# A change to a kernel

A Trainium2 kernel in Tile. Each change is traced through the code before it is run; then its result is given, and at the end why.

## The inputs

From the reference program:

~~~python
kernel_name = 'mk_decoder_preln_d1_seqx_r8_2adb53'
~~~

The reference program's inputs, by name, type and shape:

~~~text
x: float32 [32, 64, 512]
ctx_4096: float32 [32, 64, 512]
pos_BxS2: int32 [32, 64]
mask_BxSxS2_ik0: int32 [32, 64, 64]
L0_attn_in_proj_w: float32 [512, 2048]
L0_attn_conv_w: float32 [1024, 4]
L0_attn_conv_b: float32 [1024]
L0_attn_x_proj_w: float32 [64, 1024]
L0_attn_dt_proj_w: float32 [1024, 32]
L0_attn_dt_bias: float32 [1024]
L0_attn_A_log: float32 [1024, 16]
L0_attn_D_param: float32 [1024]
L0_attn_out_proj_w: float32 [512, 1024]
L0_attn_dt_ln_w: float32 [32]
L0_attn_B_ln_w: float32 [16]
L0_attn_C_ln_w: float32 [16]
L0_xattn_Wq: float32 [512, 4096]
L0_xattn_Wk: float32 [512, 1024]
L0_xattn_Wv: float32 [512, 1024]
L0_xattn_Wo: float32 [4096, 512]
L0_ffn_A_w: float32 [512, 512]
L0_ffn_B_w: float32 [512, 512]
L0_ffn_Wq_w: float32 [16, 512]
L0_ffn_keys: float32 [64, 16]
~~~

## The kernel

This version passes the check below. Parts that the changes do not touch are left out, as marked.

~~~python
import math
from contextlib import ExitStack
import concourse.bass as bass
import concourse.tile as tile
from concourse import mybir
from concourse.masks import make_identity
from concourse._compat import with_exitstack
F32 = mybir.dt.float32
F32R = mybir.dt.float32r
I32 = mybir.dt.int32
AF = mybir.ActivationFunctionType
ALU = mybir.AluOpType
AX = mybir.AxisListType
PSUM = bass.MemoryType.PSUM
DRAM = bass.MemoryType.DRAM
P = 128
NB = 32
S = 64
D = 512
T = NB * S
DIN = 1024
NST = 16
DTR = 32
KT = D // P
CH = DIN // P
HEADS = 32
KVH = 8
HD = 128
NEXP = 64
RANK = 8
LOGSET = "natural_log_exp_and_others"
GM = 256
NBM = GM // S
NTM = GM // P
NBLK = GM // 32
NE = 5
LAG = 2
LAG_O = 1
NSTK = 3
NSM = (0, 2)
NWO = 7
PRE = (0, 0, 2, 0)
POST = (1, 3, 2, 3)
NKV = (2, 2, 2, 2)
KVA = 5
LQ = 2
LO = 4
ORDER = 'S0 S1 Q Q T0 T1 Q O0 Q O1'
NWQ = 6
NSTG = 4
KVF = 1
GA = 512
NBA = GA // S
NTA = GA // P
# ... lines 55 to 80 left out
):
    nc = tc.nc
    PE, DVE, ACT, POOL, SP = nc.tensor, nc.vector, nc.scalar, nc.gpsimd, nc.sync
    dram = ctx.enter_context(tc.tile_pool(name="dram", bufs=1, space=DRAM))
    x1_d = dram.tile([T, D], F32, name="x1_d")
    k_d = dram.tile([KVH, HD, T], F32, name="k_d")
    v_d = dram.tile([T // P, P, KVH * HD], F32, name="v_d")
    hl_d = dram.tile([2 * HEADS + 2 * KT, P, 2, D], F32, name="hl_d")
    cs_d = dram.tile([2, P, T], F32, name="cs_d")
    kvw_d = dram.tile([2 * KVH, P, 2, KT, P], F32, name="kvw_d")
    const = ctx.enter_context(tc.tile_pool(name="const", bufs=1))
    ident = const.tile([P, P], F32, name="ident")
    make_identity(nc, ident)
    ACT.preload_act_table_set(LOGSET)
    def rsqrt_newton(pool, ms, n, tag):
        lg = pool.tile([P, n], F32, tag=tag + "_lg", name=tag + "_lg")
        ACT.activation(lg, ms, AF.Ln)
        r0 = pool.tile([P, n], F32, tag=tag + "_r0", name=tag + "_r0")
        ACT.activation(r0, lg, AF.Exp, scale=-0.5)
        t = pool.tile([P, n], F32, tag=tag + "_t", name=tag + "_t")
        DVE.tensor_tensor(t, r0, r0, ALU.mult)
        DVE.tensor_tensor(t, t, ms, ALU.mult)
        DVE.tensor_scalar(t, t, -0.5, 1.5, ALU.mult, ALU.add)
        r = pool.tile([P, n], F32, tag=tag + "_r", name=tag + "_r")
        DVE.tensor_tensor(r, r0, t, ALU.mult)
        return r
    def layernorm(pool, xts, tag):
        n = len(xts)
        mv = pool.tile([P, n, 2], F32, tag=tag + "_mv", name=tag + "_mv")
        for j, xt in enumerate(xts):
            st = pool.tile([P, 6], F32, tag=tag + "_st", name=tag + "_st")
            DVE.bn_stats(st, xt)
            DVE.bn_aggr(mv[:, j, :], st)
        var = pool.tile([P, n], F32, tag=tag + "_var", name=tag + "_var")
        DVE.tensor_scalar(var, mv[:, :, 1], 1e-5, None, ALU.add)
        rstd = rsqrt_newton(pool, var, n, tag)
        return mv, rstd
    def mamba():
        with ExitStack() as mctx:
            wp = mctx.enter_context(tc.tile_pool(name="m_w", bufs=1))
            p1 = mctx.enter_context(tc.tile_pool(name="m_p1", bufs=1))
            p2 = mctx.enter_context(tc.tile_pool(name="m_p2", bufs=2))
            ep = mctx.enter_context(tc.tile_pool(name="m_e", bufs=NE))
            ps_s = mctx.enter_context(tc.tile_pool(name="m_ps_s", bufs=2, space=PSUM))
            ps_m = mctx.enter_context(tc.tile_pool(name="m_ps_m", bufs=2, space=PSUM))
            ps_t = mctx.enter_context(tc.tile_pool(name="m_ps_t", bufs=1, space=PSUM))
            ps_d = mctx.enter_context(tc.tile_pool(name="m_ps_d", bufs=1, space=PSUM))
            nw = DTR + 2 * NST
            wx = wp.tile([P, CH, nw], F32, name="wx")
            SP.dma_start(wx, w_x)
            wdt = wp.tile([DTR + 1, DIN], F32, name="wdt")
            SP.dma_start(wdt, w_dt)
            cw = wp.tile([P, CH, 4], F32, name="cw")
            SP.dma_start(cw, conv_w)
            cb = wp.tile([P, CH], F32, name="cb")
            SP.dma_start(cb, conv_b)
            dp = wp.tile([P, CH], F32, name="dp")
            SP.dma_start(dp, d_par)
            lnw = wp.tile([P, nw], F32, name="lnw")
            SP.dma_start(lnw, ln_w.unsqueeze(0).broadcast_to([P, nw]))
            alog = wp.tile([P, CH * NST], F32, name="alog")
            SP.dma_start(alog, a_log)
            a_neg = wp.tile([P, CH * NST], F32, name="a_neg")
            ACT.activation(a_neg, alog, AF.Exp)
            DVE.tensor_scalar(a_neg, a_neg, -1.0, -1e-25, ALU.mult, ALU.min)
            identr = wp.tile([P, P], F32R, name="identr")
            ACT.activation(identr, ident, AF.Copy)
            sel = wp.tile([P, 4, 4, 32], F32, name="sel")
# ... lines 149 to 153 left out
            delta = wp.tile([P, 32], F32, name="delta")
# ... lines 155 to 157 left out
            hl = wp.tile([P, NBLK, 2, 2, 32], F32R, name="hl")
            POOL.memset(hl.bitcast(F32), 0.0)
            dtrT2 = []
            for i in range(2):
                t = wp.tile([DTR + 1, GM], F32, name=f"dtrT{i}")
                POOL.memset(t[DTR : DTR + 1, :], 1.0)
                dtrT2.append(t)
            class G:
                pass
            def front(g):
                v = G()
                v.g = g
                r0 = g * GM
                xts = []
                for j in range(NTM):
                    xt = p1.tile([P, D], F32, tag=f"xt{j}", name="xt", bufs=1)
                    SP.dma_start(xt, x[r0 + j * P : r0 + (j + 1) * P, :])
                    xts.append(xt)
                mv, rstd = layernorm(p2, xts, "mln")
                xnT = p2.tile([P, KT, GM], F32, tag="xnT", name="xnT", bufs=1)
                for j in range(NTM):
                    xn = p2.tile([P, D], F32, tag="ab", name="xn", bufs=1)
                    DVE.tensor_scalar(
                        xn, xts[j], mv[:, j, 0:1], rstd[:, j : j + 1], ALU.subtract, ALU.mult
                    )
                    pt = ps_t.tile([P, KT, P], F32, tag="pt", name="pt")
                    for k in range(KT):
                        PE.transpose(pt[:, k, :], xn[:, k * P : (k + 1) * P], ident)
                    ACT.activation(xnT[:, :, j * P : (j + 1) * P], pt, AF.Copy)
                yield v
                v.xc = p2.tile([P, CH, GM], F32, tag="xc", name="xc", bufs=2)
                for c2 in range(CH):
                    if c2 == CH // 2:
                        yield from dtbc(v)
                        v.zs = p2.tile([P, CH, GM], F32, tag="zs", name="zs", bufs=2)
                    pm = ps_m.tile([P, 2, NBM, S], F32, tag="pm", name="pm")
                    for h in range(2):
                        c = 2 * c2 + h
                        wi = p2.tile([P, KT, P], F32, tag="wi", name="wi", bufs=3)
                        SP.dma_start(wi, w_in[c])
                        for k in range(KT):
                            PE.matmul(
                                pm[:, h, :, :],
                                wi[:, k, :],
                                xnT[:, k, :],
                                start=(k == 0),
                                stop=(k == KT - 1),
# ... lines 205 to 237 left out
            def dtbc(v):
# ... lines 239 to 241 left out
                pp = ps_t.tile([P, NTM, nw], F32, tag="pt", name="pp")
# ... lines 243 to 251 left out
                ssm = p2.tile([P, NTM, nw], F32, tag="ssm", name="ssm")
                ACT.activation(ssm, pp, AF.Copy)
                sq = p2.tile([P, NTM, nw], F32, tag="sq", name="sq", bufs=1)
                DVE.tensor_tensor(sq, ssm, ssm, ALU.mult)
                ms = p2.tile([P, 3, NTM], F32, tag="ms", name="ms")
# ... lines 257 to 273 left out
                pd = ps_t.tile([DTR, NTM, P], F32, tag="pt", name="pd")
# ... lines 275 to 277 left out
                pc = ps_t.tile([NST, NTM, P], F32, tag="pt", name="pc")
                for j in range(NTM):
                    PE.transpose(pc[:, j, :], ssm[:, j, DTR + NST : nw], ident)
                cT = p2.tile([NST, GM], F32, tag="cT", name="cT", bufs=1)
                DVE.tensor_copy(cT, pc.rearrange("p a b -> p (a b)"))
                c_d = dram.tile([NBM, NST, S], F32, tag="c_d", name="c_d", bufs=2)
# ... lines 284 to 287 left out
                for b in range(NBM // 2):
                    cr = p2.tile([P, 2, NST, S], F32, tag="crep", name="crep", bufs=3)
# ... lines 290 to 293 left out
                pb = ps_t.tile([P, NTM, 4, NST], F32, tag="pt", name="pb")
# ... lines 295 to 303 left out
                bst = p2.tile([P, NBLK, NST], F32R, tag="bst", name="bst")
                pbv = pb.rearrange("p j q n -> p (j q) n")
                ACT.activation(bst, pbv, AF.Copy)
                DVE.tensor_tensor(
                    bst[64:128], pbv[64:128], bst[64:128].bitcast(F32), ALU.subtract
                )
                v.dgs = []
                for bk in range(NBLK):
                    dg = p2.tile([P, NST, 32], F32R, tag="dg", name="dg", bufs=12)
                    DVE.tensor_tensor(
                        dg,
                        bst[:, bk, :].bitcast(F32).unsqueeze(2).broadcast_to([P, NST, 32]),
                        delta.unsqueeze(1).broadcast_to([P, NST, 32]),
                        ALU.mult,
                    )
                    v.dgs.append(dg)
                yield v
            def prep(v, c2):
                pdt = ps_d.tile([P, 2, GM], F32, tag="pd", name="pdt")
# ... lines 323 to 331 left out
                ab = p2.tile([P, 2, GM], F32, tag="ab", name="ab", bufs=1)
                ACT.activation(ab, pdt, AF.Abs)
                ACT.activation(ab, ab, AF.Exp, scale=-1.0)
                w1 = p2.tile([P, 2, GM], F32, tag="w1", name="w1", bufs=1)
                ACT.activation(w1, ab, AF.Identity, bias=1.0)
                lg = p2.tile([P, 2, GM], F32, tag="lg", name="lg", bufs=1)
# ... lines 338 to 340 left out
                dt = p2.tile([P, 2, GM], F32, tag="dt", name="dt")
                DVE.scalar_tensor_tensor(dt, pdt, 0.0, lg, ALU.max, ALU.add)
                dtx = p2.tile([P, 2, GM], F32, tag="w1", name="dtx", bufs=1)
# ... lines 344 to 346 left out
                for h in range(2):
# ... lines 348 to 356 left out
                    st = p2.tile([P, NBLK, P], F32R, tag="st", name="st", bufs=NSTK)
                    for b4 in range(NBLK // 4):
                        pst = ps_d.tile([P, 4, P], F32R, tag="pd", name="pst")
# ... lines 360 to 367 left out
            def scan(v, c2, dt, sts):
                for h in range(2):
# ... lines 370 to 372 left out
                    for o in range(2):
                        e = ep.tile([P, NBM, 8, S], F32, tag="e", name="e")
# ... lines 375 to 382 left out
                        for b2 in range(NBM // 2):
                            pss = ps_s.tile([P, 2, 8, S], F32, tag="pss", name="pss")
# ... lines 385 to 419 left out
                    def fin(v=v, c=c, e0=es[0]):
                        ys = p2.tile([P, NBM, S], F32, tag="ys", name="ys")
                        ysf = ys.rearrange("p b t -> p (b t)")
                        if c % NSM[1] < NSM[0]:
                            py = ps_t.tile([P, NBM, S], F32, tag="pt", name="py")
# ... lines 425 to 441 left out
            def back(g, v):
                r0 = g * GM
                pos_ = [ps_m.tile([P, D], F32, tag="pm", name="po") for _ in range(NTM)]
                for c in range(CH):
                    wo = p2.tile([P, D], F32, tag="wo", name="wo", bufs=3)
# ... lines 447 to 455 left out
                for j in range(NTM):
                    xr = p2.tile([P, D], F32, tag="xr", name="xr", bufs=1)
                    SP.dma_start(xr, x[r0 + j * P : r0 + (j + 1) * P, :])
                    DVE.tensor_tensor(xr, pos_[j], xr, ALU.add)
                    SP.dma_start(x1_d[r0 + j * P : r0 + (j + 1) * P, :], xr)
            def kv_units(g):
                r0 = g * GM
                cx = p2.tile([P, 2, KT, GM], F32R, tag="cx", name="cx", bufs=1)
                for k2 in range(KT // 2):
                    stg = p2.tile([P, 2, GM], F32, tag="kvs", name="cstg", bufs=2)
                    SP.dma_start(
                        stg,
                        ctxT[k2 * 2 * P : (k2 + 1) * 2 * P, r0 : r0 + GM].rearrange(
                            "(k p) t -> p k t", p=P
                        ),
                    )
                    ks = slice(2 * k2, 2 * k2 + 2)
                    ACT.activation(cx[:, 0, ks, :], stg, AF.Copy)
                    DVE.tensor_tensor(
                        cx[:, 1, ks, :], stg, cx[:, 0, ks, :].bitcast(F32), ALU.subtract
                    )
                cs = p2.tile([P, NTM, 2, HD], F32, tag="kvs", name="cs", bufs=2)
                for j in range(NTM):
                    pi = p2.tile([P, 1], I32, tag="pi", name="pi")
                    SP.dma_start(pi, pos[r0 + j * P : r0 + (j + 1) * P].unsqueeze(1))
                    POOL.indirect_dma_start(
                        out=cs[:, j].rearrange("p a d -> p (a d)"),
                        out_offset=None,
                        in_=rope_tab,
                        in_offset=bass.IndirectOffsetOnAxis(ap=pi[:, 0:1], axis=0),
                    )
                pt = ps_m.tile([P, 2, NTM, P], F32, tag="pm", name="pcs")
                for j in range(NTM):
                    for i in range(2):
                        PE.transpose(pt[:, i, j, :], cs[:, j, i, :], ident)
                ct = p2.tile([P, 2, NTM * P], F32, tag="kvs", name="ct", bufs=2)
                ACT.activation(ct, pt.rearrange("p i j t -> p i (j t)"), AF.Copy)
                SP.dma_start(cs_d[:, :, r0 : r0 + GM].rearrange("i p t -> p i t"), ct)
                for u in range(KVH):
                    pm = ps_m.tile([P, 2, GM], F32, tag="pm", name="pkv")
                    for i in range(2):
                        w = p2.tile([P, 2, KT, P], F32R, tag="kvw", name="kvw", bufs=2)
                        if g == 0:
                            stg = p2.tile([P, KT, P], F32, tag="kvs", name="wstg", bufs=2)
                            SP.dma_start(stg, w_kv[2 * u + i])
                            ACT.activation(w[:, 0], stg, AF.Copy)
                            DVE.tensor_tensor(w[:, 1], stg, w[:, 0].bitcast(F32), ALU.subtract)
                            SP.dma_start(kvw_d[2 * u + i], w.bitcast(F32))
                        else:
                            SP.dma_start(w.bitcast(F32), kvw_d[2 * u + i])
                        if u < KVH // 2:
# ... lines 507 to 515 left out
                        else:
                            wv = w.rearrange("p a (k h) d -> p a k (h d)", h=2)
                            for j in range(NTM):
                                for k in range(2):
                                    for a, b in ((0, 0), (0, 1), (1, 0)):
                                        PE.matmul(
                                            pm[:, j, :],
                                            cx[:, a, 2 * i + k, j * P : (j + 1) * P],
                                            wv[:, b, k, :],
                                            start=(i + j + k + a + b == 0),
                                            stop=(i == 1 and j == 1 and k == 1 and a == 1),
                                        )
                    o = p2.tile([P, 2, GM], F32, tag="kvs", name="kvo", bufs=2)
                    ACT.activation(o, pm, AF.Copy)
                    if u < KVH // 2:
                        SP.dma_start(
                            k_d[2 * u : 2 * u + 2, :, r0 : r0 + GM].rearrange("h d t -> d h t"), o
                        )
                    else:
                        vs_ = slice((u - KVH // 2) * 2 * HD, (u - KVH // 2 + 1) * 2 * HD)
                        SP.dma_start(
                            v_d[g * NTM : (g + 1) * NTM, :, vs_].rearrange("j p d -> p j d"), o
                        )
                    yield
# ... lines 540 to 548 left out
            for k in range(ng * npair):
# ... lines 550 to 552 left out
                if g + 1 < ng:
                    for _ in range(PRE[c2]):
                        vs[g + 1] = next(gen)
                cur = nxt
                if k + 1 < ng * npair:
                    g1, c1 = divmod(k + 1, npair)
                    nxt = prep(vs[g1], c1)
                scan(vs[g], c2, *cur)
                if g + 1 < ng:
                    for _ in range(POST[c2]):
                        vs[g + 1] = next(gen)
                for _ in range(NKV[c2]):
                    next(kvg)
            while pend:
                pend.pop(0)()
    def attention():
        with ExitStack() as actx:
            wp = actx.enter_context(tc.tile_pool(name="a_w", bufs=1))
            p2 = actx.enter_context(tc.tile_pool(name="a_p2", bufs=2))
            ps_q = actx.enter_context(tc.tile_pool(name="a_ps_q", bufs=2, space=PSUM))
            ps_s = actx.enter_context(tc.tile_pool(name="a_ps_s", bufs=2, space=PSUM))
            ps_t = actx.enter_context(tc.tile_pool(name="a_ps_t", bufs=1, space=PSUM))
            ps_v = actx.enter_context(tc.tile_pool(name="a_ps_v", bufs=2, space=PSUM))
            ps_o = actx.enter_context(tc.tile_pool(name="a_ps_o", bufs=1, space=PSUM))
            WQ = SP
            fk = wp.tile([NST, NEXP], F32, name="fk")
            SP.dma_start(fk, f_k)
            neg = wp.tile([P, 1], F32, name="neg")
            DVE.memset(neg, -1e9 * math.sqrt(HD))
            SCALE = 1.0 / math.sqrt(HD)
            def load_w(g, j, src, tag, bufs):
                w = p2.tile([P, 2, D], F32R, tag=tag, name=tag, bufs=bufs)
                if g == 0:
                    stg = p2.tile([P, D], F32, tag="stg", name="stg", bufs=NSTG)
                    SP.dma_start(stg, src)
                    ACT.activation(w[:, 0], stg, AF.Copy)
                    POOL.tensor_tensor(w[:, 1], stg, w[:, 0].bitcast(F32), ALU.subtract)
                    WQ.dma_start(hl_d[j], w.bitcast(F32))
                else:
                    SP.dma_start(w.bitcast(F32), hl_d[j])
                return w[:, 0], w[:, 1]
            frs = wp.tile([P, KT, NST], F32, name="frs")
            SP.dma_start(frs, f_r)
            frh = wp.tile([P, KT, NST], F32R, name="frh")
            frl = wp.tile([P, KT, NST], F32R, name="frl")
            ACT.activation(frh, frs, AF.Copy)
            DVE.tensor_tensor(frl, frs, frh.bitcast(F32), ALU.subtract)
            def mm3(o, lh, ll, rh, rl, first, last):
                PE.matmul(o, lh, rh, start=first, stop=False)
                PE.matmul(o, lh, rl, start=False, stop=False)
                PE.matmul(o, ll, rh, start=False, stop=last)
            class G:
                pass
            def normed_T(v, tag):
                mv, rstd = layernorm(p2, v.accs, tag)
                hi = p2.tile([P, KT, GA], F32R, tag="xh", name="xh", bufs=2)
                lo = p2.tile([P, KT, GA], F32R, tag="xl", name="xl", bufs=2)
                for j in range(NTA):
                    xn = p2.tile([P, D], F32, tag="t1", name="xn", bufs=2)
                    DVE.tensor_scalar(
                        xn, v.accs[j], mv[:, j, 0:1], rstd[:, j : j + 1], ALU.subtract, ALU.mult
                    )
                    pt = ps_t.tile([P, KT, P], F32, tag="pt", name="pt")
                    for k in range(KT):
                        PE.transpose(pt[:, k, :], xn[:, k * P : (k + 1) * P], ident)
                    js = slice(j * P, (j + 1) * P)
                    ACT.activation(hi[:, :, js], pt, AF.Copy)
                    DVE.tensor_tensor(lo[:, :, js], pt, hi[:, :, js].bitcast(F32), ALU.subtract)
                return hi, lo
            def prelim(g):
                v = G()
                v.g = g
                r0 = g * GA
                b0 = g * NBA
                v.accs = []
                for j in range(NTA):
                    a = p2.tile([P, D], F32, tag=f"acc{j}", name="acc", bufs=2)
                    SP.dma_start(a, x1_d[r0 + j * P : r0 + (j + 1) * P, :])
                    v.accs.append(a)
                v.cosT = p2.tile([P, GA], F32, tag="cosT", name="cosT", bufs=2)
                v.sinT = p2.tile([P, GA], F32, tag="sinT", name="sinT", bufs=2)
                SP.dma_start(v.cosT, cs_d[0, :, r0 : r0 + GA])
                SP.dma_start(v.sinT, cs_d[1, :, r0 : r0 + GA])
                mk = p2.tile([P, NBA, S], I32, tag="mk", name="mk", bufs=1)
                for h in range(2):
                    SP.dma_start(mk[64 * h : 64 * h + 64], mask[:, b0 : b0 + NBA, :])
                v.mz = p2.tile([P, NBA, S], I32, tag="mz", name="mz", bufs=2)
                DVE.tensor_scalar(v.mz, mk, 0, None, ALU.is_equal)
                v.xh, v.xl = normed_T(v, "aln")
                return v
            def rope(v, pq, o):
                t1 = p2.tile([P, GA], F32, tag="t1", name="t1", bufs=2)
                DVE.tensor_tensor(t1, pq, v.cosT, ALU.mult)
                t2 = p2.tile([P, GA], F32, tag="t2", name="t2", bufs=2)
                DVE.tensor_tensor(t2[0:64], pq[64:128], v.sinT[64:128], ALU.mult)
                DVE.tensor_tensor(t2[64:128], pq[0:64], v.sinT[0:64], ALU.mult)
                POOL.tensor_tensor(
                    o,
                    t1.rearrange("p (b t) -> p b t", t=S),
                    t2.rearrange("p (b t) -> p b t", t=S),
                    ALU.add,
                )
            def proj(v, kv):
# ... lines 656 to 659 left out
                if kv % 2 == 0:
                    v.vt = p2.tile([P, NTA, 2 * HD], F32, tag="vt", name="vt")
# ... lines 662 to 669 left out
                pk = p2.tile([P, GA], F32, tag="kr", name="kr")
                SP.dma_start(pk, k_d[kv, :, tg : tg + GA])
                w.kT = p2.tile([P, NBA, S], F32, tag="kT", name="kT")
                rope(v, pk, w.kT)
                w.qT = p2.tile([P, NBA, 4, S], F32, tag="qT", name="qT", bufs=2)
                w.wos = []
                return w
            def load_q(j):
                if j < n * 4:
                    wqs.append(load_w(j // HEADS, j % HEADS, w_q[j % HEADS], "wq", NWQ))
            def load_o(j):
                if j < n * 4:
                    wos.append(load_w(j // HEADS, HEADS + j % HEADS, w_o[j % HEADS], "wo", NWO))
            def qhead(v, w, j):
                load_q(j + LQ)
                load_o(j + LO)
                qh, ql = wqs.pop(0)
                pq = ps_q.tile([P, GA], F32, tag="pq", name="pq")
                for k in range(KT):
                    mm3(pq, qh[:, k * HD : (k + 1) * HD], ql[:, k * HD : (k + 1) * HD], v.xh[:, k, :], v.xl[:, k, :], k == 0, k == KT - 1)
                rope(v, pq, w.qT[:, :, j % 4, :])
            def attn_s(v, w, u):
                pS = ps_s.tile([P, 2, 4, S], F32, tag="pS", name="pS")
# ... lines 693 to 709 left out
                mx = p2.tile([P, 8], F32, tag="mx", name="mx")
                DVE.tensor_reduce(mx, pS8, AX.X, ALU.max)
                e = p2.tile([P, 8, S], F32, tag="e", name="e", bufs=2)
# ... lines 713 to 716 left out
                sm = p2.tile([P, 8], F32, tag="sm", name="sm")
                DVE.tensor_reduce(sm, e, AX.X, ALU.add)
                DVE.reciprocal(sm, sm)
                en = p2.tile([P, 2, 4, S], F32, tag="en", name="en", bufs=2)
# ... lines 721 to 727 left out
            def attn_t(v, w, u):
                pT = ps_t.tile([P, 2, 2, P], F32, tag="pt", name="pT")
# ... lines 730 to 736 left out
                aT = p2.tile([P, 2, 2 * P], F32, tag="aT", name="aT", bufs=2)
                ACT.activation(aT, pT.rearrange("p a b t -> p a (b t)"), AF.Copy)
                xTh = p2.tile([P, 4, 4 * S], F32R, tag="xTh", name="xTh", bufs=2)
                xTl = p2.tile([P, 4, 4 * S], F32R, tag="xTl", name="xTl", bufs=2)
                for bb in range(2):
                    pv = ps_v.tile([P, 2, 4, S], F32, tag="pv", name="pav")
# ... lines 743 to 755 left out
            def attn_o(v, w, u):
# ... lines 757 to 760 left out
                for jj in range(2):
                    js = slice(jj * P, (jj + 1) * P)
                    po = ps_o.tile([P, D], F32, tag="po", name="po")
                    for h in range(4):
                        mm3(
                            po,
                            xTh[:, h, js],
                            xTl[:, h, js],
                            w.wos[h][0],
                            w.wos[h][1],
                            h == 0,
                            h == 3,
                        )
                    a = v.accs[2 * u + jj]
                    DVE.tensor_tensor(a, po, a, ALU.add)
            def ffn(v):
                r0 = v.g * GA
                xh, xl = normed_T(v, "fln")
                fas = [load_w(v.g, 2 * HEADS + k, f_a[k], "wq", NWQ) for k in range(KT)]
                pr_ = ps_q.tile([P, GA], F32, tag="pq", name="prq")
                for k in range(KT):
                    mm3(
                        pr_[0:NST, :],
                        frh[:, k, :],
                        frl[:, k, :],
                        xh[:, k, :],
                        xl[:, k, :],
# ... lines 788 to 790 left out
                rq = p2.tile([NST, GA], F32, tag="t2", name="rq", bufs=2)
                ACT.activation(rq, pr_[0:NST, :], AF.Copy)
                fbs = None
                for j in range(NTA):
                    js = slice(j * P, (j + 1) * P)
                    psc = ps_s.tile([P, NEXP], F32, tag="pS", name="psc")
                    PE.matmul(psc, rq[:, js], fk, start=True, stop=True)
                    sc = p2.tile([P, NEXP], F32, tag="sc", name="sc")
                    ACT.activation(sc, psc, AF.Copy)
                    m1 = p2.tile([P, 8], F32, tag="m1", name="m1")
                    DVE.max(m1, sc)
                    s2 = p2.tile([P, NEXP], F32, tag="s2", name="s2")
                    DVE.match_replace(s2, m1, sc, -3.0e38)
                    m2 = p2.tile([P, 8], F32, tag="m2", name="m2")
                    DVE.max(m2, s2)
                    DVE.match_replace(s2, m2, s2, -3.0e38)
                    DVE.tensor_scalar(s2, s2, -3.0e38, None, ALU.is_equal)
                    DVE.tensor_scalar(sc, sc, m1[:, 0:1], None, ALU.subtract)
                    ACT.activation(sc, sc, AF.Exp)
                    DVE.tensor_tensor(sc, sc, s2, ALU.mult)
                    gs = p2.tile([P, 1], F32, tag="gs", name="gs")
                    DVE.tensor_reduce(gs, sc, AX.X, ALU.add)
                    DVE.reciprocal(gs, gs)
                    DVE.tensor_scalar(sc, sc, gs, None, ALU.mult)
                    pz = ps_v.tile([P, D], F32, tag="pv", name="pz")
                    for k in range(KT):
                        mm3(pz, xh[:, k, js], xl[:, k, js], fas[k][0], fas[k][1], k == 0, k == KT - 1)
                    if fbs is None:
                        fbs = []
                        for k in range(KT):
                            fbs.append(
                                load_w(
                                    v.g, 2 * HEADS + KT + k, f_b[k], "xTh" if k % 2 else "xTl", 2
                                )
                            )
                    zg = p2.tile([P, NEXP, RANK], F32, tag="t1", name="zg", bufs=2)
                    DVE.tensor_tensor(
                        zg,
                        pz.rearrange("p (e r) -> p e r", r=RANK),
                        sc.unsqueeze(2).broadcast_to([P, NEXP, RANK]),
                        ALU.mult,
                    )
                    pt = ps_t.tile([P, KT, P], F32, tag="pt", name="ptz")
                    zf = zg.rearrange("p e r -> p (e r)")
                    for k in range(KT):
                        PE.transpose(pt[:, k, :], zf[:, k * P : (k + 1) * P], ident)
                    zh = p2.tile([P, KT, P], F32R, tag="en", name="zh", bufs=2)
                    zl = p2.tile([P, KT, P], F32R, tag="e", name="zl", bufs=2)
                    ACT.activation(zh, pt, AF.Copy)
                    DVE.tensor_tensor(zl, pt, zh.bitcast(F32), ALU.subtract)
                    po = ps_o.tile([P, D], F32, tag="po", name="pfo")
                    for k in range(KT):
                        mm3(po, zh[:, k, :], zl[:, k, :], fbs[k][0], fbs[k][1], k == 0, k == KT - 1)
                    DVE.scalar_tensor_tensor(v.accs[j], po, 2.0, v.accs[j], ALU.mult, ALU.add)
                    SP.dma_start(out[r0 + j * P : r0 + (j + 1) * P, :], v.accs[j])
            n = (T // GA) * KVH
            wqs, wos = [], []
            vs = {0: prelim(0)}
            for j in range(LQ):
                load_q(j)
            for j in range(LO):
                load_o(j)
            nxt = proj(vs[0], 0)
            for h in range(4):
                qhead(vs[0], nxt, h)
            for i in range(n):
# ... lines 857 to 861 left out
                if i + 1 < n:
                    g1, k1 = divmod(i + 1, KVH)
                    nxt = proj(vs[g1], k1)
                for op in ORDER.split():
                    if op == "Q":
                        if i + 1 < n:
                            qhead(vs[g1], nxt, h)
                            h += 1
                    else:
                        f = {"S": attn_s, "T": attn_t, "O": attn_o}[op[0]]
                        f(v, w, int(op[1]))
                if kv == KVF and g > 0:
                    ffn(vs[g - 1])
            ffn(vs[g])
    mamba()
    attention()
_OUT_SHAPE = (NB, S, D)
def _layout(np, i):
    def c(a):
        return np.ascontiguousarray(a)
    def slabs(w, n):
        k = w.shape[0] // P
        return c(w.reshape(k, P, -1, n).transpose(2, 1, 0, 3))
    def rows(w):
        return c(w.reshape(-1, P, w.shape[1]).transpose(1, 0, 2))
    def chan(v):
        return c(v.reshape(CH, P, -1).transpose(1, 0, 2).reshape(P, -1))
# ... lines 889 to 919 left out
    cs, sn = np.cos(fr).astype(np.float32), np.sin(fr).astype(np.float32)
    a["rope_tab"] = c(np.concatenate([cs, cs, sn, -sn], 1))
    return a
def kernel(**inputs):
# ... lines 924 to 929 left out
    for name, a in laid.items():
        arrays[f"in_{name}"] = a
        args.append(
            nc.dram_tensor(
# ... lines 934 to 936 left out
    args.append(nc.dram_tensor("out_0", (T, D), F32, kind="ExternalOutput").ap())
# ... lines 938 to 942 left out
~~~

## The check

Each version is built for the chip and then run in the instruction-level simulator with its race detector on. The run must end, and the outputs must be finite and agree with the reference within bounds. A version can fail by a data race, a semaphore race, a deadlock, NaN or inf, wrong values, a read of memory that it has not written, or a refusal by the build. The simulator fills memory that was never written with NaN and refuses most reads of bytes that still belong to an earlier tile. Tile gives a tile its slot at its first write; tiles of one tag take their slots in the order in which the code first writes them, while other ready work may be reordered; a deadlock over slots is found when the kernel is built. The race detector takes semaphore waits and drains, with what follows from them, as order. Queue order serves between TensorE's matmuls and transposes, except in the row-tile case below; on another engine it does not order a compute instruction's write after an earlier compute instruction's read, whatever the distance. It also counts as data races, when nothing orders them, two engines on one PSUM bank and 32-partition quadrant, reads included; two matmuls from different row tiles of one tiling mode into one bank and quadrant; and two Pool instructions in which different Q7 cores both read or both write the same 16 partitions, the cores being counted from each operand's start partition. A wait on an engine's compute instruction covers its earlier compute instructions. Most reads of SBUF or PSUM bytes last written under another tensor's name are refused, padding included.

## Change 1, to the kernel above

~~~diff
--- before.py
+++ after.py
@@ -42,6 +42,7 @@
 PRE = (0, 0, 2, 0)
 POST = (1, 3, 2, 3)
 NKV = (2, 2, 2, 2)
+NKVE = (3, 3, 2, 0)
 KVA = 5
 LQ = 2
 LO = 4
@@ -117,14 +118,15 @@
         return mv, rstd
     def mamba():
         with ExitStack() as mctx:
+            mf = mctx.enter_context(tc.tile_pool(name="m_f", bufs=1))
+            mg = mctx.enter_context(tc.tile_pool(name="m_g", bufs=1))
             wp = mctx.enter_context(tc.tile_pool(name="m_w", bufs=1))
-            p1 = mctx.enter_context(tc.tile_pool(name="m_p1", bufs=1))
             p2 = mctx.enter_context(tc.tile_pool(name="m_p2", bufs=2))
             ep = mctx.enter_context(tc.tile_pool(name="m_e", bufs=NE))
-            ps_s = mctx.enter_context(tc.tile_pool(name="m_ps_s", bufs=2, space=PSUM))
-            ps_m = mctx.enter_context(tc.tile_pool(name="m_ps_m", bufs=2, space=PSUM))
             ps_t = mctx.enter_context(tc.tile_pool(name="m_ps_t", bufs=1, space=PSUM))
             ps_d = mctx.enter_context(tc.tile_pool(name="m_ps_d", bufs=1, space=PSUM))
+            ps_m = mctx.enter_context(tc.tile_pool(name="m_ps_m", bufs=2, space=PSUM))
+            ps_s = mctx.enter_context(tc.tile_pool(name="m_ps_s", bufs=2, space=PSUM))
             nw = DTR + 2 * NST
             wx = wp.tile([P, CH, nw], F32, name="wx")
             SP.dma_start(wx, w_x)
@@ -170,11 +172,11 @@
                 r0 = g * GM
                 xts = []
                 for j in range(NTM):
-                    xt = p1.tile([P, D], F32, tag=f"xt{j}", name="xt", bufs=1)
+                    xt = mf.tile([P, D], F32, tag=f"xt{j}", name="xt", bufs=1)
                     SP.dma_start(xt, x[r0 + j * P : r0 + (j + 1) * P, :])
                     xts.append(xt)
                 mv, rstd = layernorm(p2, xts, "mln")
-                xnT = p2.tile([P, KT, GM], F32, tag="xnT", name="xnT", bufs=1)
+                xnT = mf.tile([P, KT, GM], F32, tag="xnT", name="xnT", bufs=1)
                 for j in range(NTM):
                     xn = p2.tile([P, D], F32, tag="ab", name="xn", bufs=1)
                     DVE.tensor_scalar(
@@ -193,7 +195,7 @@
                     pm = ps_m.tile([P, 2, NBM, S], F32, tag="pm", name="pm")
                     for h in range(2):
                         c = 2 * c2 + h
-                        wi = p2.tile([P, KT, P], F32, tag="wi", name="wi", bufs=3)
+                        wi = mf.tile([P, KT, P], F32, tag="wi", name="wi", bufs=3)
                         SP.dma_start(wi, w_in[c])
                         for k in range(KT):
                             PE.matmul(
@@ -309,7 +311,7 @@
                 )
                 v.dgs = []
                 for bk in range(NBLK):
-                    dg = p2.tile([P, NST, 32], F32R, tag="dg", name="dg", bufs=12)
+                    dg = mg.tile([P, NST, 32], F32R, tag="dg", name="dg", bufs=12)
                     DVE.tensor_tensor(
                         dg,
                         bst[:, bk, :].bitcast(F32).unsqueeze(2).broadcast_to([P, NST, 32]),
@@ -460,9 +462,9 @@
                     SP.dma_start(x1_d[r0 + j * P : r0 + (j + 1) * P, :], xr)
             def kv_units(g):
                 r0 = g * GM
-                cx = p2.tile([P, 2, KT, GM], F32R, tag="cx", name="cx", bufs=1)
+                cx = mf.tile([P, 2, KT, GM], F32R, tag="cx", name="cx", bufs=1)
                 for k2 in range(KT // 2):
-                    stg = p2.tile([P, 2, GM], F32, tag="kvs", name="cstg", bufs=2)
+                    stg = mf.tile([P, 2, GM], F32, tag="kvs", name="cstg", bufs=2)
                     SP.dma_start(
                         stg,
                         ctxT[k2 * 2 * P : (k2 + 1) * 2 * P, r0 : r0 + GM].rearrange(
@@ -474,7 +476,7 @@
                     DVE.tensor_tensor(
                         cx[:, 1, ks, :], stg, cx[:, 0, ks, :].bitcast(F32), ALU.subtract
                     )
-                cs = p2.tile([P, NTM, 2, HD], F32, tag="kvs", name="cs", bufs=2)
+                cs = mf.tile([P, NTM, 2, HD], F32, tag="kvs", name="cs", bufs=2)
                 for j in range(NTM):
                     pi = p2.tile([P, 1], I32, tag="pi", name="pi")
                     SP.dma_start(pi, pos[r0 + j * P : r0 + (j + 1) * P].unsqueeze(1))
@@ -488,15 +490,15 @@
                 for j in range(NTM):
                     for i in range(2):
                         PE.transpose(pt[:, i, j, :], cs[:, j, i, :], ident)
-                ct = p2.tile([P, 2, NTM * P], F32, tag="kvs", name="ct", bufs=2)
+                ct = mf.tile([P, 2, NTM * P], F32, tag="kvs", name="ct", bufs=2)
                 ACT.activation(ct, pt.rearrange("p i j t -> p i (j t)"), AF.Copy)
                 SP.dma_start(cs_d[:, :, r0 : r0 + GM].rearrange("i p t -> p i t"), ct)
                 for u in range(KVH):
                     pm = ps_m.tile([P, 2, GM], F32, tag="pm", name="pkv")
                     for i in range(2):
-                        w = p2.tile([P, 2, KT, P], F32R, tag="kvw", name="kvw", bufs=2)
+                        w = mf.tile([P, 2, KT, P], F32R, tag="kvw", name="kvw", bufs=2)
                         if g == 0:
-                            stg = p2.tile([P, KT, P], F32, tag="kvs", name="wstg", bufs=2)
+                            stg = mf.tile([P, KT, P], F32, tag="kvs", name="wstg", bufs=2)
                             SP.dma_start(stg, w_kv[2 * u + i])
                             ACT.activation(w[:, 0], stg, AF.Copy)
                             DVE.tensor_tensor(w[:, 1], stg, w[:, 0].bitcast(F32), ALU.subtract)
@@ -525,7 +527,7 @@
                                             start=(i + j + k + a + b == 0),
                                             stop=(i == 1 and j == 1 and k == 1 and a == 1),
                                         )
-                    o = p2.tile([P, 2, GM], F32, tag="kvs", name="kvo", bufs=2)
+                    o = mf.tile([P, 2, GM], F32, tag="kvs", name="kvo", bufs=2)
                     ACT.activation(o, pm, AF.Copy)
                     if u < KVH // 2:
                         SP.dma_start(
@@ -561,17 +563,18 @@
                 if g + 1 < ng:
                     for _ in range(POST[c2]):
                         vs[g + 1] = next(gen)
-                for _ in range(NKV[c2]):
+                for _ in range((NKV if g + 1 < ng else NKVE)[c2]):
                     next(kvg)
             while pend:
                 pend.pop(0)()
     def attention():
         with ExitStack() as actx:
+            af = actx.enter_context(tc.tile_pool(name="a_f", bufs=2))
             wp = actx.enter_context(tc.tile_pool(name="a_w", bufs=1))
             p2 = actx.enter_context(tc.tile_pool(name="a_p2", bufs=2))
+            ps_t = actx.enter_context(tc.tile_pool(name="a_ps_t", bufs=1, space=PSUM))
             ps_q = actx.enter_context(tc.tile_pool(name="a_ps_q", bufs=2, space=PSUM))
             ps_s = actx.enter_context(tc.tile_pool(name="a_ps_s", bufs=2, space=PSUM))
-            ps_t = actx.enter_context(tc.tile_pool(name="a_ps_t", bufs=1, space=PSUM))
             ps_v = actx.enter_context(tc.tile_pool(name="a_ps_v", bufs=2, space=PSUM))
             ps_o = actx.enter_context(tc.tile_pool(name="a_ps_o", bufs=1, space=PSUM))
             WQ = SP
@@ -580,8 +583,9 @@
             neg = wp.tile([P, 1], F32, name="neg")
             DVE.memset(neg, -1e9 * math.sqrt(HD))
             SCALE = 1.0 / math.sqrt(HD)
-            def load_w(g, j, src, tag, bufs):
-                w = p2.tile([P, 2, D], F32R, tag=tag, name=tag, bufs=bufs)
+            def load_w(g, j, src, tag, bufs, w=None):
+                if w is None:
+                    w = p2.tile([P, 2, D], F32R, tag=tag, name=tag, bufs=bufs)
                 if g == 0:
                     stg = p2.tile([P, D], F32, tag="stg", name="stg", bufs=NSTG)
                     SP.dma_start(stg, src)
@@ -603,21 +607,22 @@
                 PE.matmul(o, ll, rh, start=False, stop=last)
             class G:
                 pass
-            def normed_T(v, tag):
-                mv, rstd = layernorm(p2, v.accs, tag)
-                hi = p2.tile([P, KT, GA], F32R, tag="xh", name="xh", bufs=2)
-                lo = p2.tile([P, KT, GA], F32R, tag="xl", name="xl", bufs=2)
-                for j in range(NTA):
-                    xn = p2.tile([P, D], F32, tag="t1", name="xn", bufs=2)
+            def normed_T(accs, hi, lo, j0, tag):
+                mv, rstd = layernorm(p2, accs, tag)
+                for j in range(len(accs)):
+                    xn = af.tile([P, D], F32, tag="t1", name="xn", bufs=2)
                     DVE.tensor_scalar(
-                        xn, v.accs[j], mv[:, j, 0:1], rstd[:, j : j + 1], ALU.subtract, ALU.mult
+                        xn, accs[j], mv[:, j, 0:1], rstd[:, j : j + 1], ALU.subtract, ALU.mult
                     )
                     pt = ps_t.tile([P, KT, P], F32, tag="pt", name="pt")
                     for k in range(KT):
                         PE.transpose(pt[:, k, :], xn[:, k * P : (k + 1) * P], ident)
-                    js = slice(j * P, (j + 1) * P)
+                    js = slice((j0 + j) * P, (j0 + j + 1) * P)
                     ACT.activation(hi[:, :, js], pt, AF.Copy)
                     DVE.tensor_tensor(lo[:, :, js], pt, hi[:, :, js].bitcast(F32), ALU.subtract)
+            def new_x():
+                hi = af.tile([P, KT, GA], F32R, tag="xh", name="xh", bufs=2)
+                lo = af.tile([P, KT, GA], F32R, tag="xl", name="xl", bufs=2)
                 return hi, lo
             def prelim(g):
                 v = G()
@@ -626,7 +631,7 @@
                 b0 = g * NBA
                 v.accs = []
                 for j in range(NTA):
-                    a = p2.tile([P, D], F32, tag=f"acc{j}", name="acc", bufs=2)
+                    a = af.tile([P, D], F32, tag=f"acc{j}", name="acc", bufs=2)
                     SP.dma_start(a, x1_d[r0 + j * P : r0 + (j + 1) * P, :])
                     v.accs.append(a)
                 v.cosT = p2.tile([P, GA], F32, tag="cosT", name="cosT", bufs=2)
@@ -638,10 +643,11 @@
                     SP.dma_start(mk[64 * h : 64 * h + 64], mask[:, b0 : b0 + NBA, :])
                 v.mz = p2.tile([P, NBA, S], I32, tag="mz", name="mz", bufs=2)
                 DVE.tensor_scalar(v.mz, mk, 0, None, ALU.is_equal)
-                v.xh, v.xl = normed_T(v, "aln")
+                v.xh, v.xl = new_x()
+                normed_T(v.accs, v.xh, v.xl, 0, "aln")
                 return v
             def rope(v, pq, o):
-                t1 = p2.tile([P, GA], F32, tag="t1", name="t1", bufs=2)
+                t1 = af.tile([P, GA], F32, tag="t1", name="t1", bufs=2)
                 DVE.tensor_tensor(t1, pq, v.cosT, ALU.mult)
                 t2 = p2.tile([P, GA], F32, tag="t2", name="t2", bufs=2)
                 DVE.tensor_tensor(t2[0:64], pq[64:128], v.sinT[64:128], ALU.mult)
@@ -773,28 +779,46 @@
                         )
                     a = v.accs[2 * u + jj]
                     DVE.tensor_tensor(a, po, a, ALU.add)
-            def ffn(v):
+            def ffn(v, u):
                 r0 = v.g * GA
-                xh, xl = normed_T(v, "fln")
-                fas = [load_w(v.g, 2 * HEADS + k, f_a[k], "wq", NWQ) for k in range(KT)]
-                pr_ = ps_q.tile([P, GA], F32, tag="pq", name="prq")
+                nj = NTA // 2
+                if u == 0:
+                    v.fx = new_x()
+                xh, xl = v.fx
+                normed_T(v.accs[u * nj : (u + 1) * nj], xh, xl, u * nj, "fln")
+                if u == 0:
+                    v.fas = [load_w(v.g, 2 * HEADS + k, f_a[k], "wq", NWQ) for k in range(KT)]
+                    v.fbs = []
+                    for k in range(KT):
+                        fb = None
+                        if v.g + 1 == T // GA:
+                            if k % 2 == 0:
+                                fbt = p2.tile([P, 2, 2, D], F32R, tag="qT", name="fbt", bufs=2)
+                            fb = fbt[:, k % 2]
+                        v.fbs.append(
+                            load_w(
+                                v.g, 2 * HEADS + KT + k, f_b[k], "xTh" if k % 2 else "xTl", 2, fb
+                            )
+                        )
+                fas, fbs = v.fas, v.fbs
+                us = slice(u * nj * P, (u + 1) * nj * P)
+                pr_ = ps_q.tile([P, nj * P], F32, tag="pq", name="prq")
                 for k in range(KT):
                     mm3(
                         pr_[0:NST, :],
                         frh[:, k, :],
                         frl[:, k, :],
-                        xh[:, k, :],
-                        xl[:, k, :],
+                        xh[:, k, us],
+                        xl[:, k, us],
                         k == 0,
                         k == KT - 1,
                     )
-                rq = p2.tile([NST, GA], F32, tag="t2", name="rq", bufs=2)
+                rq = p2.tile([NST, nj * P], F32, tag="t2", name="rq", bufs=2)
                 ACT.activation(rq, pr_[0:NST, :], AF.Copy)
-                fbs = None
-                for j in range(NTA):
-                    js = slice(j * P, (j + 1) * P)
+                scs = []
+                for j in range(nj):
                     psc = ps_s.tile([P, NEXP], F32, tag="pS", name="psc")
-                    PE.matmul(psc, rq[:, js], fk, start=True, stop=True)
+                    PE.matmul(psc, rq[:, j * P : (j + 1) * P], fk, start=True, stop=True)
                     sc = p2.tile([P, NEXP], F32, tag="sc", name="sc")
                     ACT.activation(sc, psc, AF.Copy)
                     m1 = p2.tile([P, 8], F32, tag="m1", name="m1")
@@ -812,28 +836,25 @@
                     DVE.tensor_reduce(gs, sc, AX.X, ALU.add)
                     DVE.reciprocal(gs, gs)
                     DVE.tensor_scalar(sc, sc, gs, None, ALU.mult)
+                    scs.append(sc)
+                zgs = []
+                for j in range(nj):
+                    js = slice((u * nj + j) * P, (u * nj + j + 1) * P)
                     pz = ps_v.tile([P, D], F32, tag="pv", name="pz")
                     for k in range(KT):
                         mm3(pz, xh[:, k, js], xl[:, k, js], fas[k][0], fas[k][1], k == 0, k == KT - 1)
-                    if fbs is None:
-                        fbs = []
-                        for k in range(KT):
-                            fbs.append(
-                                load_w(
-                                    v.g, 2 * HEADS + KT + k, f_b[k], "xTh" if k % 2 else "xTl", 2
-                                )
-                            )
-                    zg = p2.tile([P, NEXP, RANK], F32, tag="t1", name="zg", bufs=2)
+                    zg = af.tile([P, NEXP, RANK], F32, tag="t1", name="zg", bufs=2)
                     DVE.tensor_tensor(
                         zg,
                         pz.rearrange("p (e r) -> p e r", r=RANK),
-                        sc.unsqueeze(2).broadcast_to([P, NEXP, RANK]),
+                        scs[j].unsqueeze(2).broadcast_to([P, NEXP, RANK]),
                         ALU.mult,
                     )
+                    zgs.append(zg.rearrange("p e r -> p (e r)"))
+                for j in range(nj):
                     pt = ps_t.tile([P, KT, P], F32, tag="pt", name="ptz")
-                    zf = zg.rearrange("p e r -> p (e r)")
                     for k in range(KT):
-                        PE.transpose(pt[:, k, :], zf[:, k * P : (k + 1) * P], ident)
+                        PE.transpose(pt[:, k, :], zgs[j][:, k * P : (k + 1) * P], ident)
                     zh = p2.tile([P, KT, P], F32R, tag="en", name="zh", bufs=2)
                     zl = p2.tile([P, KT, P], F32R, tag="e", name="zl", bufs=2)
                     ACT.activation(zh, pt, AF.Copy)
@@ -841,8 +862,9 @@
                     po = ps_o.tile([P, D], F32, tag="po", name="pfo")
                     for k in range(KT):
                         mm3(po, zh[:, k, :], zl[:, k, :], fbs[k][0], fbs[k][1], k == 0, k == KT - 1)
-                    DVE.scalar_tensor_tensor(v.accs[j], po, 2.0, v.accs[j], ALU.mult, ALU.add)
-                    SP.dma_start(out[r0 + j * P : r0 + (j + 1) * P, :], v.accs[j])
+                    a = v.accs[u * nj + j]
+                    DVE.scalar_tensor_tensor(a, po, 2.0, a, ALU.mult, ALU.add)
+                    SP.dma_start(out[r0 + (u * nj + j) * P : r0 + (u * nj + j + 1) * P, :], a)
             n = (T // GA) * KVH
             wqs, wos = [], []
             vs = {0: prelim(0)}
@@ -870,9 +892,11 @@
                     else:
                         f = {"S": attn_s, "T": attn_t, "O": attn_o}[op[0]]
                         f(v, w, int(op[1]))
+                        if i + 1 == n and op[0] == "O":
+                            ffn(v, int(op[1]))
                 if kv == KVF and g > 0:
-                    ffn(vs[g - 1])
-            ffn(vs[g])
+                    ffn(vs[g - 1], 0)
+                    ffn(vs[g - 1], 1)
     mamba()
     attention()
 _OUT_SHAPE = (NB, S, D)
~~~

### Trace

1. The diff, hunk by hunk.
 - Constants: `NKVE = (3, 3, 2, 0)` is added.
 - `mamba` pools: `mf` and `mg` open first, `p1` goes, and the PSUM pools are reordered to t, d, m, s.
 - Tags `xt{j}`, `xnT`, `wi`, `cx`, `kvs`, `kvw` move to `mf`; `dg` moves to `mg`.
 - The kv pump takes `NKVE` in the last group.
 - `attention` pools: `af` opens first and `ps_t` is the first PSUM pool. `t1`, `xh`, `xl`, `acc{j}` move to `af`.
 - `load_w` takes an optional destination `w`.
 - `normed_T` takes a list of accs, destinations and an offset; `new_x` allocates.
 - `ffn(v, u)` does half the tiles. `fas`, `fbs` and `fx` are kept on `v`, and the last group puts `fbs` in tag `qT`.
 - `pr_` and `rq` are 256 wide. The j loop is split in three, with `scs` and `zgs`.
 - Callers: the last pass calls `ffn(v, 0)` after O0 and `ffn(v, 1)` after O1; other groups call both halves at `kv == KVF`.

2. PSUM totals. In `mamba`, `pt` is 4*128*4 = 2048 B, one bank; `pd` is one bank; `pm` is 2*256*4 = 2048 B, two slots; `pss` is 2*8*64*4 = 4096 B, two banks, two slots. 1+1+2+4 = 8 banks. In `attention`: `pt` 1, `pq` 2, `pS` 2, `pv` 2, `po` 1 = 8. The reorder changes addresses, not these totals. `pss` now starts at bank 4, and each half of 8*64 = 512 fp32 is still exactly one bank.

3. SBUF totals. Every moved tile carries its own `bufs`, so `mf` and `mg` with bufs=1 and `af` with bufs=2 do not alter slot counts. `xt` had bufs=1 in `p1` and keeps it. `t1` has three printed users (xn, rope's t1, zg), each 2048 B, and all three went to `af`, so no printed use leaves a second `t1` behind in `p2`. `fbt` is 2*2*512*4 = 8192 B against `qT` at 8*4*64*4 = 8192 B, so the slot does not grow. The grand total cannot be formed with lines left out, and growth is nil.

4. Does the kv pump still match the generator? `kv_units` yields once per u, 8 times. `NKV` sums to 8 and `NKVE` to 3+3+2+0 = 8. The construction of `kvg` is in left-out lines, but the per-group number of `next` calls is unchanged. For g = 7 the units run 3 at c2 = 0, 3 at c2 = 1, 2 at c2 = 2. `range(0)` at c2 = 3 pulls nothing, hence no StopIteration.

5. Does the faster pump hold a slot too long? Only `cx` (and nothing in PSUM) lives across a `yield` in `kv_units`; `pm`, `kvw` and `kvs` tiles are finished within a unit. `cx` of g = 7 has bufs=1 and reuses g = 6's slot after unit 7 of g = 6, all earlier in code. `k_d`, `v_d` and `cs_d` are complete before `attention()` begins to trace. Every later user of `pm` (front, back) allocates between whole units, so two slots remain enough as far as the printed lines go.

6. New placement of `af` over bytes that `mf` used: who orders the first write? These pools close at the end of `mctx`, and the attention pools open afterwards. Tile generates releases that depend on all accessors, and waits follow them. The SP loads of `acc` also read `x1_d`, a tracked DRAM tile. No manual semaphore or critical section was removed.

7. `normed_T` indexing. In `prelim` it gets 4 accs and j0 = 0, with `js` 0..511, as before. In `ffn` u = 0: accs 0,1, columns 0..255. In u = 1: accs[2:4], j0 = 2, columns 256..511. `mv[:, j, 0:1]` and `rstd[:, j : j + 1]` use local j = 0,1, and `mv` is [P,2,2], so nothing is out of range. Tag `fln_*` always has n = 2.

8. Are only written parts of `fx` read? `pr_` reads `xh[:, k, us]` with `us` = 0:256 or 256:512. `pz` reads js = (2u+j)*128 onward, in the same half. Each half was written by the `normed_T` of the same call, so no NaN enters from the unwritten half at u = 0.

9. Slots of `xh`/`xl`, bufs=2. Take g = 1, kv = 1: xh(0), xh(1), then fx(0). fx(0) needs xh(0)'s slot, whose last read was in group 0's q heads, earlier in code. Then xh(2) needs xh(1) free. Where `prelim` is called inside the loop is left out, but the number and order of these allocations per group are unchanged: one pair per `prelim`, one pair per ffn. In the last group fx(3) takes xh(2)'s or fx(2)'s slot, finished long before; the last q head of group 3 also precedes it.

10. Slots of `wq`, bufs 6. At kv = 1 `wqs` holds LQ = 2 prefetched pairs, and `fas` adds 4: 6 live. Nothing in u = 0 or u = 1 allocates another `wq` after them. In the last pass `load_q` stops at n*4 = 128, all 128 heads are popped, and `fas` needs 4 of 6. O1 between the two halves uses `w.wos`, tag `wo`. This holds without a cycle.

11. The critical one: `fbs` in the last group. By O0, T0 and T1 have each filled `xTh` and `xTl`, and O1 has still to read T1's. Of four loads under `xTh`/`xTl` with bufs 2, two would then wait on a later read. The code sidesteps that: `v.g + 1 == T // GA` gives 3 + 1 == 4, so `fb` is given and `load_w` skips its own tile. k = 0 creates fbt A, k = 1 fills `A[:, 1]`, k = 2 creates B, k = 3 fills `B[:, 1]`. A takes qT(30), B takes qT(31). Is qT(31) finished? S0 and S1 come first in `ORDER`, and after O0 only `attn_o(…,1)` remains; its printed lines read `xTh`, `xTl`, `w.wos`, `v.accs`. Its four opening lines are left out and are not guessed at. No `qT` tile is created after that.

12. Shapes there: `fbt[:, k % 2]` is [P, 2, D]; `w.bitcast(F32)` matches `hl_d[j]` [P, 2, D]; g = 3 takes the else branch. `hl_d` index 64+4+3 = 71 < 72 and was written when ffn ran for g = 0. The return `w[:, 0]`, `w[:, 1]` is [P, D] F32R, the same operand form as before.

13. `fbs` in other groups: both halves run after O1, so T1's tiles are read already. Two `xTl` and two `xTh` fill both slots and stay live through u = 1, in which neither tag is allocated. The next user is the next i's T0, after them in code. For g = 0, `stg` has 4 slots, each consumed by ACT, then Pool.

14. Two live tiles per tag in the split loop. `scs`: tag `sc`, default 2, 2 live. `zgs`: tag `t1`, 2 slots, 2 live; xn of both tiles finished before, and no `t1` comes between zg0 and the transposes. The third loop uses `en`, `e`, `pt`, `po` and creates no `t1` or `sc`. In the last group, `en` of S1 was read in T1, before O0. `s2`, `m1`, `m2`, `gs` are consumed inside an iteration.

15. PSUM use in `ffn`: `pr_[0:NST, :]` is written by a `start` matmul at k = 0 with N = 256, then read on the same 16 partitions. `rq` is [16, 256] and `rq[:, j * P : ...]` with j = 0,1 stays inside. `psc` has its own start. `po` and `pt` have one slot each and one live tile at a time, O1's `po` following pfo.

16. Data order in the last pass: accs 0,1 receive their last add in O0 of kv = 7, since `a = v.accs[2 * u + jj]`. `ffn(v, 0)` follows and updates only them; O1 touches 2,3. Output rows are r0 + (2u+j)*128, covering 0..3 once. `ffn(vs[g])` after the loop is gone, replaced by `i + 1 == n`, i = 31, kv = 7; groups 0 to 2 are served at kv = 1 of g = 1, 2, 3. Every group is written exactly once.

17. Weighing. No wrong index, unwritten read or slot cycle appears. The riskiest new access is fbt B over qT(31) while O1 is pending; `ORDER` placing S0 and S1 before O0 closes it, together with `fb = fbt[:, k % 2]` keeping `xTh`/`xTl` free. What remains is the left-out lines and the total space. The forecast is a pass.

Verdict before the run: it passes the check (chance of passing: 89 in 100).

### Result

The version passed the check.

## Why change 1 passed

A near version deadlocked:

~~~text
DeadlockException: Deadlock detected!
Tile xTl_19073 (needed by I-19074, InstDMACopy from kernel.py::595) is waiting for a slot of tag 'xTl' (without tag= or offset=, a tile's tag is its name) of pool 'a_p2' (bufs=2); all of that tag's slots are held by xTl_18983, xTl_19069.
Tile xTh_19075 (needed by I-19076, InstDMACopy from kernel.py::595) is waiting for a slot of tag 'xTh' (without tag= or offset=, a tile's tag is its name) of pool 'a_p2' (bufs=2); all of that tag's slots are held by xTh_18982, xTh_19071.
Tile pfo_19193 (needed by I-19194, InstMatmult from kernel.py::604) is waiting for a slot of tag 'po' of pool 'a_ps_o' (bufs=1); all of that tag's slots are held by pfo_19169.
[cut]
~~~

From that version to this one:

~~~diff
--- before.py
+++ after.py
@@ -584,6 +584,7 @@
             DVE.memset(neg, -1e9 * math.sqrt(HD))
             SCALE = 1.0 / math.sqrt(HD)
-            def load_w(g, j, src, tag, bufs):
-                w = p2.tile([P, 2, D], F32R, tag=tag, name=tag, bufs=bufs)
+            def load_w(g, j, src, tag, bufs, w=None):
+                if w is None:
+                    w = p2.tile([P, 2, D], F32R, tag=tag, name=tag, bufs=bufs)
                 if g == 0:
                     stg = p2.tile([P, D], F32, tag="stg", name="stg", bufs=NSTG)
@@ -788,8 +789,16 @@
                 if u == 0:
                     v.fas = [load_w(v.g, 2 * HEADS + k, f_a[k], "wq", NWQ) for k in range(KT)]
-                    v.fbs = [
-                        load_w(v.g, 2 * HEADS + KT + k, f_b[k], "xTh" if k % 2 else "xTl", 2)
-                        for k in range(KT)
-                    ]
+                    v.fbs = []
+                    for k in range(KT):
+                        fb = None
+                        if v.g + 1 == T // GA:
+                            if k % 2 == 0:
+                                fbt = p2.tile([P, 2, 2, D], F32R, tag="qT", name="fbt", bufs=2)
+                            fb = fbt[:, k % 2]
+                        v.fbs.append(
+                            load_w(
+                                v.g, 2 * HEADS + KT + k, f_b[k], "xTh" if k % 2 else "xTl", 2, fb
+                            )
+                        )
                 fas, fbs = v.fas, v.fbs
                 us = slice(u * nj * P, (u + 1) * nj * P)
~~~

The place most likely to break is the last group's `ffn(v, 0)`, issued after O0 while O1 is still to come. T1's `xTh` and `xTl` tiles wait for O1, so each tag (bufs=2) has one slot left for four `f_b` loads, two per tag.

The near version used those tags. In its message, `xTl_18983` and `xTh_18982` are likely T1's tiles, and `xTl_19069` and `xTh_19071` likely the k = 0 and 1 loads. `xTl_19073` and `xTh_19075`, the k = 2 and 3 loads, find no slot. `pfo_19193` waits behind `pfo_19169`, likely short of those weights. O1, which would free the slots, comes later in the code.

Here `if v.g + 1 == T // GA:` holds for group 3. `fb = fbt[:, k % 2]` and `if w is None:` make `load_w` skip its own tile. Two `qT` tiles hold the four weights, at 8192 B each, the size of `qT` itself. S0 and S1 precede O0 in `ORDER`, and no further `qT` tile follows. In groups 0 to 2 the old tags remain, safe because both halves follow O1.

The deciding rule, from the check's text and the message, is that a tile needs a free slot of its tag at its first write. The build found the near version's deadlock, so no program reached a chip.

The trace in hindsight. The forecast was right, for the real cause: step 11 decided it, with step 13 for the other groups.

Step 9 is false twice. "xh(2) needs xh(1) free": fx(0) holds the other slot and is finished after `ffn(vs[g - 1], 1)`, so that slot serves and xh(1) need not be free. "fx(3) takes xh(2)'s or fx(2)'s slot": the order is xh0, xh1, fx0, xh2, fx1, xh3, fx2, fx3, so the last two holders are xh(3) and fx(2). Both are past their last reads, so its conclusion stands.

Steps 4, 5, 9 and 11 lean partly on left-out lines: the construction of `kvg`, the place of `prelim`, the readers of `qT` and the opening of `attn_o`. The pass settles these doubts, and total space, for the check only.

To carry over. When a stage is moved ahead of a pending consumer, count per tag the tiles that consumer still holds plus the new ones against bufs. If a tag is borrowed instead, check that enough of its earlier tiles have had their last read and that the slot does not grow, or that the space allows it.
